# A change to a kernel

A Trainium2 kernel in raw Bass. Each change is traced through the code before it is run; then its result is given, and at the end why.

## The inputs

From the reference program:

~~~python
kernel_name = 'mk_vit_tower_d2_tok_img256_r4_8f6474'
~~~

The reference program's inputs, by name, type and shape:

~~~text
x: float32 [128, 1, 64, 1000]
L0_tok_weight: float32 [1600, 64]
L0_tok_bias: float32 [64]
L0_attn_Wq: float32 [64, 64]
L0_attn_Wk: float32 [64, 64]
L0_attn_Wv: float32 [64, 64]
L0_attn_Wo: float32 [64, 64]
L0_ffn_router_w1: float32 [64, 32]
L0_ffn_router_b1: float32 [32]
L0_ffn_router_w2: float32 [32, 6]
L0_ffn_router_b2: float32 [6]
L0_ffn_expert_w1: float32 [6, 64, 64]
L0_ffn_expert_b1: float32 [6, 64]
L0_ffn_expert_w2: float32 [6, 64, 64]
L0_ffn_expert_b2: float32 [6, 64]
L0_ffn_expert_w3: float32 [6, 64, 64]
L0_ffn_expert_b3: float32 [6, 64]
L1_attn_Wq_comp: float32 [64, 64]
L1_attn_Wkv_comp: float32 [64, 64]
L1_attn_Wqc: float32 [64, 48]
L1_attn_Wqr: float32 [64, 16]
L1_attn_Wkc: float32 [64, 48]
L1_attn_Wkr: float32 [64, 16]
L1_attn_Wv: float32 [64, 64]
L1_ffn_router_w: float32 [8, 64]
L1_ffn_w1: float32 [8, 64, 64]
L1_ffn_b1: float32 [8, 64]
L1_ffn_w2: float32 [8, 64, 64]
L1_ffn_b2: float32 [8, 64]
~~~

## The kernel

This version passes the check below. Parts that the changes do not touch are left out, as marked.

~~~python
from contextlib import ExitStack
import concourse.bass as bass
import numpy as np
from concourse import mybir
F32 = mybir.dt.float32
F32R = mybir.dt.float32r
BF16 = mybir.dt.bfloat16
ALU = mybir.AluOpType
ACT = mybir.ActivationFunctionType
AX_X = mybir.AxisListType.X
B = 128
R = 64
T = 1000
PW, SW = 25, 12
L = (T - PW) // SW + 1
D = 64
G = 8
NG = B // G
NPAIR = G // 2
HALF = NPAIR * L
E0, E1 = 6, 8
EP = 8
# ... lines 23 to 33 left out
def constants():
# ... lines 35 to 56 left out
    for tag, E in (("0", E0), ("1", E1)):
        copies = COPIES[E]
        sel = np.zeros((2, D, E // 2, 2, D), np.float32)
        part = np.zeros((2, D, 3), np.float32)
        for i in range(3):
            if i < copies:
                part[:, 3 * E * i:3 * E * (i + 1), i] = 1.0
            for e in range(E):
                sel[0, E * i + e, e // 2, e % 2, :] = 1.0
                sel[1, E * i + e, e // 2, (e + (E == E0)) % 2, :] = 1.0
        out["c_sel" + tag] = sel.reshape(2 * D, E // 2 * 2 * D)
        out["c_part" + tag] = part.reshape(2 * D, 3)
        out["c_first" + tag] = np.tile((E - np.arange(E)).astype(np.float32), (L, 1))
# ... lines 70 to 73 left out
def exists(g):
    return 0 <= g < NG
def wait(eng, sem, value):
    if value > 0:
        eng.wait_ge(sem, value)
# ... lines 79 to 81 left out
class Chain:
    def __init__(self, eng, sem):
        self.eng, self.sem, self.k = eng, sem, 0
    def mark(self, ins):
        ins.then_inc(self.sem, 1)
        self.k += 1
# ... lines 88 to 90 left out
    def __call__(self, ins):
        self.mark(ins)
# ... lines 93 to 101 left out
def build(nc, A, out):
    with ExitStack() as ctx:
        def sb(name, shape, dt=F32):
            return ctx.enter_context(nc.sbuf_tensor(name, shape, dt))
        psum = ctx.enter_context(nc.psum_tensor("bank", [128, 8, 512], F32))
# ... lines 107 to 117 left out
        attn = [relu_weights(nc, A, sb, sem, ident), rope_weights(nc, A, sb, sem, ident)]
        moe = [moe_weights(nc, A, sb, sem, layer) for layer in (0, 1)]
# ... lines 120 to 124 left out
        with ExitStack() as inner:
            P = stage_patches(nc, A, inner, sem, banks, h, stats, ident, ident16, attn, moe, norm[0])
        Z = zeroed_tiles(sb, sem)
        R = stage_relu_attention(nc, ctx, sem, psum, h, stats, ident, attn, norm[0], norm[1], Z, P, moe[0])
        with ExitStack() as inner:
            M = stage_moe(nc, inner, sem, psum, h, stats, ident, ident16, 0, moe[0], norm[1], norm[2], Z, R, None, moe[1])
            S = stage_rope_attention(nc, inner, sem, psum, h, stats, ident, attn[1], norm[2], norm[3], Z, M)
        with ExitStack() as inner:
            N = stage_moe(nc, inner, sem, psum, h, stats, ident, ident16, 1, moe[1], norm[3], None, Z, S, out, None)
# ... lines 134 to 219 left out
                go(m, 1)
                for _ in range(5):
                    go(r, 1)
                    go(m, 1)
                go(r)
                go(m, 1)
                go(s, 1)
                go(m)
                go(s, 2 * (NG - 2) + 1)
                go(n, 1)
                go(s, 3)
                go(n, 1)
                go(s, 1)
                go(n, 1)
                go(s)
                go(n)
def zeroed_tiles(sb, sem):
    Z = Tiles()
    Z.v = [sb(f"v{p}", [128, NPAIR * 2 * D]) for p in range(4)]
    Z.pt = [sb(f"pt{p}", [128, G, L]) for p in (0, 1)]
# ... lines 240 to 246 stand in the diff
    def sb(name, shape, dt=F32):
        return stack.enter_context(nc.sbuf_tensor(name, shape, dt))
    def sem(name):
        return new_sem(name)
    x = A["x"].rearrange("(k s) o r t -> (s o r) k t", s=2)
    image = [sb(f"image{p}", [128, NPAIR, T]) for p in range(3)]
    cols = [sb(f"cols{p}", [128, SW, UNIT // 2, NBLOCK]) for p in (0, 1)]
    weight = sb("tok_weight", [128, PW, D])
    bias = sb("tok_bias", [128, 1])
    fm = [[sb(f"tok_fm{p}{s}", [128, HALF]) for s in (0, 1)] for p in (0, 1)]
    loaded = [[sem(f"image_loaded{p}{q}") for q in (0, 1)] for p in range(3)]
    weights, consts = sem("weights_loaded"), sem("consts_loaded")
    parted = sem("image_parted")
    summed = sem("patches_summed")
    activated = sem("patches_activated")
    turned = sem("patches_turned")
    stored = sem("patches_stored")
    own = sem("patches_own")
    sum_bank = [banks[0:2], banks[2:4]]
    turn_bank = banks[4:6]
    w = A["L0_tok_weight"].rearrange("(r c) d -> r c d", c=PW)
    b1 = A["L0_tok_bias"].rearrange("(d a) -> d a", a=1)
# ... lines 269 to 279 left out
        for W in moe:
            W.load(sp)
    def gpsimd(pool):
        for W in (*attn, *moe):
# ... lines 284 to 286 left out
    def scalar(act):
# ... lines 288 to 291 left out
        act.dma_start(ident[:], A["c_ident"]).then_inc(consts, 16)
# ... lines 293 to 396 left out
class LayerNorm:
# ... lines 398 to 407 left out
    def mark(self, ins):
        self.k += 1
        ins.then_inc(self.own, 1)
    def link(self, dve, ins):
        self.mark(ins)
        dve.wait_ge(self.own, self.k)
    def scale(self, dve, part):
# ... lines 415 to 422 left out
        self.mark(dve.scalar_tensor_tensor(q, self.stats[:, cols, 2], EPS * D, self.stats[:, cols, 5], ALU.add, ALU.add))
        self.link(dve, dve.tensor_tensor(d, even, odd, ALU.subtract))
        yield
        self.mark(dve.scalar_tensor_tensor(self.mean[:, cols], d, -0.5, even, ALU.mult, ALU.add))
        self.link(dve, dve.scalar_tensor_tensor(var, d, float(n * n) / D / D, d, ALU.mult, ALU.mult))
        self.link(dve, dve.scalar_tensor_tensor(var, q, 1.0 / D, var, ALU.mult, ALU.add))
        yield
        self.link(dve, dve.tensor_scalar(d.bitcast(bits), var.bitcast(bits), 1, None, ALU.arith_shift_right))
        self.link(dve, dve.tensor_scalar(d.bitcast(bits), d.bitcast(bits), -1, 0x5F3759DF, ALU.mult, ALU.add))
        yield
        self.link(dve, dve.tensor_tensor(q, d, d, ALU.mult))
        self.link(dve, dve.tensor_tensor(q, q, var, ALU.mult))
        yield
        self.link(dve, dve.scalar_tensor_tensor(q, q, -10.0 / 3, q, ALU.add, ALU.mult))
        self.link(dve, dve.scalar_tensor_tensor(d, q, 5.0, d, ALU.add, ALU.mult))
        yield
        self.link(dve, dve.tensor_tensor(q, d, d, ALU.mult))
        self.link(dve, dve.scalar_tensor_tensor(q, q, -0.5 * 0.375 ** 3, var, ALU.mult, ALU.mult))
        dve.scalar_tensor_tensor(self.rstd[:, cols], q, 1.5 * 0.375, d, ALU.add, ALU.mult).then_inc(self.scaled, 1)
# ... lines 442 to 447 left out
    def normalise(self, pool, g):
        pool.wait_ge(self.scaled, 1 + sum(end <= g for end in self.ends))
        wait(pool, self.normed, g)
        mean, rstd = (t[:, G * g:G * g + G].unsqueeze(2) for t in (self.mean, self.rstd))
        pool.tensor_tensor(self.centred[:], slots(self.h, g), mean.broadcast_to([L, G, D]), ALU.subtract).then_inc(self.shifted, 1)
        pool.wait_ge(self.shifted, g + 1)
        if self.halves:
            pool.tensor_tensor(self.rows(g).rearrange("p (j s) d -> p s j d", s=2), self.centred[:].rearrange("p (s j) d -> p s j d", s=2),
                               self.rstd[:, G * g:G * g + G].rearrange("p (s j) -> p s j", s=2).unsqueeze(3).broadcast_to([L, 2, NPAIR, D]),
                               ALU.mult).then_inc(self.normed, 1)
        else:
            pool.tensor_tensor(self.rows(g), self.centred[:], rstd.broadcast_to([L, G, D]), ALU.mult).then_inc(self.normed, 1)
def relu_weights(nc, A, sb, sem, ident):
    W = Tiles()
    raw = sb("ra_raw", [D, 4, D])
    wo_t = sb("ra_wo_t", [D, D])
    W.qk = sb("ra_w_qk", [128, 128])
    W.vo = sb("ra_w_vo", [128, 128])
    W.mask = sb("ra_mask", [L, L])
# ... lines 467 to 470 left out
    def load(eng):
        for i, n in enumerate(("L0_attn_Wq", "L0_attn_Wk", "L0_attn_Wv", "L0_attn_Wo")):
            eng.dma_start(raw[:, i, :], A[n]).then_inc(loaded, 16)
        eng.dma_start(W.mask[:], A["c_relu_mask"]).then_inc(loaded, 16)
    def multiply(pe, k, bank):
        if k == 0:
            pe.wait_ge(loaded, 5 * 16)
            for s in (0, 1):
                pe.matmul(bank[s * D:(s + 1) * D, s * D:(s + 1) * D], raw[:, 0, :], raw[:, 1, :], start=True, stop=True)
            pe.transpose(bank[0:D, 3 * D:4 * D], raw[:, 3, :], ident[0:D, 0:D]).then_inc(in_bank, 1)
        else:
            pe.wait_ge(placed, 3)
            for s in (0, 1):
                mm = pe.matmul(bank[s * D:(s + 1) * D, s * D:(s + 1) * D], raw[:, 2, :], wo_t[:], start=True, stop=True)
            mm.then_inc(in_bank, 1)
    def place(dve, k, bank):
        dve.wait_ge(cleared, 2)
        dve.wait_ge(in_bank, k + 1)
        for s in (0, 1):
            block = slice(s * D, (s + 1) * D)
            dve.tensor_copy((W.vo if k else W.qk)[block, block], bank[block, block]).then_inc(placed, 1)
        if k == 0:
            dve.tensor_copy(wo_t[:], bank[0:D, 3 * D:4 * D]).then_inc(placed, 1)
    W.clear, W.load, W.multiply, W.put = clear, load, multiply, place
    W.placed, W.n_placed = placed, 5
    return W
def rope_weights(nc, A, sb, sem, ident):
    W = Tiles()
# ... lines 499 to 501 left out
    W.w = sb("sa_w", [128, 4, 128])
    W.place = sb("sa_place", [128, 128])
    W.rope = sb("sa_rope", [128, L])
    W.bias = sb("sa_bias", [L, L])
# ... lines 506 to 508 left out
    def load(eng):
        for i, n in enumerate(("L1_attn_Wq_comp", "L1_attn_Wkv_comp")):
            eng.dma_start(comp[:, i, :], A[n]).then_inc(loaded, 16)
        for i, n in enumerate(("L1_attn_Wqc", "L1_attn_Wkc")):
            eng.dma_start(heads[:, i, 0:ROPE0], A[n]).then_inc(loaded, 16)
        for i, n in enumerate(("L1_attn_Wqr", "L1_attn_Wkr")):
            eng.dma_start(heads[:, i, ROPE0:D], A[n]).then_inc(loaded, 16)
        eng.dma_start(heads[:, 2, :], A["L1_attn_Wv"]).then_inc(loaded, 16)
        eng.dma_start(W.rope[:], A["c_rope"]).then_inc(loaded, 16)
        eng.dma_start(W.place[:], A["c_place"]).then_inc(loaded, 16)
        eng.dma_start(W.bias[:], A["c_causal_bias"]).then_inc(loaded, 16)
    def multiply(pe, k, bank):
        if k == 0:
            pe.wait_ge(loaded, 10 * 16)
            for i in (0, 1):
                mm = pe.transpose(bank[0:D, D * i:D * i + D], comp[:, i, :], ident[0:D, 0:D])
            mm.then_inc(in_bank, 1)
        else:
            pe.wait_ge(placed, 1)
            for i in range(3):
                for s in (0, 1):
                    mm = pe.matmul(bank[s * D:(s + 1) * D, D * i:D * i + D], comp_t[:, min(i, 1), :], heads[:, i, :], start=True, stop=True)
            mm.then_inc(in_bank, 1)
    def place(dve, k, bank):
        dve.wait_ge(in_bank, k + 1)
        if k == 0:
            dve.tensor_copy(comp_t[:], bank[0:D, 0:2 * D].rearrange("p (i d) -> p i d", d=D)).then_inc(placed, 1)
            return
        dve.wait_ge(cleared, 1)
        for s in (0, 1):
            rows, cols = slice(s * D, (s + 1) * D), slice(s * D, (s + 1) * D)
            for i in (0, 1):
                dve.tensor_copy(W.w[rows, i, s * D:s * D + ROPE0], bank[rows, D * i:D * i + ROPE0]).then_inc(placed, 1)
                for a in (0, 1):
                    at = D * i + (2 * a + s) * (D - ROPE0)
                    dve.tensor_copy(W.w[rows, 2, at:at + D - ROPE0], bank[rows, D * i + ROPE0:D * i + D]).then_inc(placed, 1)
            dve.tensor_copy(W.w[rows, 3, cols], bank[rows, 2 * D:3 * D]).then_inc(placed, 1)
    W.clear, W.load, W.multiply, W.put = clear, load, multiply, place
    W.placed, W.n_placed = placed, 15
    return W
def stage_relu_attention(nc, stack, new_sem, psum, h, stats, ident, weights, mine, following, Z, before, later):
    def sb(name, shape, dt=F32):
        return stack.enter_context(nc.sbuf_tensor(name, shape, dt))
    def sem(name):
        return new_sem("ra_" + name)
    xt = [sb(f"ra_xt{p}", [128, HALF]) for p in (0, 1)]
    q = [sb(f"ra_q{p}", [128, HALF]) for p in (0, 1)]
    W = weights[0]
    x_bank, q_bank, v_bank, o_bank = psum[:, 0, :], psum[:, 1, :], psum[:, 6, :], [psum[:, 7, :], psum[:, 5, :]]
    s_bank = psum[0:L, 2:4, :].rearrange("p s (j c) -> p (s j) c", c=128)[:, :, 0:L]
    normed = mine.normed
    v, pt = Z.v, Z.pt
    x_turned = sem("x_turned")
    x_ready = sem("x_ready")
    q_done = sem("q_done")
    v_done = sem("v_done")
    q_ready = sem("q_ready")
    v_ready = sem("v_ready")
    scored = sem("scored")
    weighed = sem("weighed")
    mixed = sem("mixed")
    added = sem("added")
    def gpsimd(pool):
        pool.wait_ge(before.parted, 4 * NU)
# ... lines 573 to 580 stand in the diff
        for f in range(AHEAD, NG):
            step(f)
            if f == NG - 2:
                pool.wait_ge(normed, NG - 1)
                following.normalise(pool, 0)
                pool.wait_ge(following.normed, 1)
        pool.wait_ge(normed, NG)
        for f in range(1, AHEAD):
            following.normalise(pool, f)
    def scalar(act):
        def copy_x(g):
            act.wait_ge(x_turned, g + 1)
            act.activation(xt[g % 2][:], x_bank[:, 0:HALF], ACT.Copy).then_inc(x_ready, 1)
        def copy_qv(g):
            act.wait_ge(q_done, g + 1)
            wait(act, scored, g - 1)
            act.activation(q[g % 2][:], q_bank[:, 0:HALF], ACT.Copy).then_inc(q_ready, 1)
            act.wait_ge(v_done, g + 1)
            wait(act, mixed, g - 2)
            if g == 0:
                act.wait_ge(Z.pool_cleared, 4)
            act.activation(v[g % 3][0:L, :], v_bank[0:L, :], ACT.Copy).then_inc(v_ready, 1)
        copy_x(0)
        copy_x(1)
        yield
        copy_qv(0)
        def step(g):
            if exists(g + 2):
                copy_x(g + 2)
# ... lines 610 to 675 left out
    def vector(dve):
        scale_mine, scale_next, scale_more = mine.scale(dve, 2), following.scale(dve, 0), following.scale(dve, 1)
        prepare = later.prepare(dve)
        for i, t in enumerate(pt):
            dve.memset(t[:], 0.0).then_inc(Z.dve_cleared, 1)
        dve.wait_ge(Z.dve_cleared, 2)
        yield
        def add(g):
            dve.wait_ge(mixed, g + 1)
            dve.tensor_tensor(slots(h, g), o_bank[g % 2][0:L, :].rearrange("p (b d) -> p b d", d=D), slots(h, g), ALU.add).then_inc(added, 1)
# ... lines 686 to 690 left out
        def weigh(g):
            dve.wait_ge(scored, g + 1)
            wait(dve, mixed, g - 1)
            dve.scalar_tensor_tensor(
                pt[g % 2][0:L], s_bank, 0.0, W.mask[:].unsqueeze(1).broadcast_to([L, G, L]), ALU.max, ALU.mult).then_inc(weighed, 1)
        for g in range(NG):
# ... lines 697 to 700 left out
            if exists(g - 1):
                add(g - 1)
# ... lines 703 to 714 left out
        add(NG - 1)
# ... lines 716 to 719 left out
def stage_rope_attention(nc, stack, new_sem, psum, h, stats, ident, W, mine, following, Z, before):
    def sb(name, shape, dt=F32):
        return stack.enter_context(nc.sbuf_tensor(name, shape, dt))
# ... lines 723 to 729 left out
    top = sb("sa_top", [L, G])
# ... lines 731 to 740 left out
    v, pt = Z.v, Z.pt
# ... lines 742 to 770 left out
    def scalar(act):
        def copy_x(g):
            act.wait_ge(x_turned, g + 1)
            act.activation(xt[g % 2][:], xo_bank[:, 0:HALF], ACT.Copy).then_inc(x_ready, 1)
        def copy_qk(g):
            act.wait_ge(qk_done, g + 1)
            wait(act, scored, g - 1)
            act.activation(qk[g % 2][:], qk_bank, ACT.Copy).then_inc(qk_ready, 1)
        def copy_v(g):
            act.wait_ge(v_done, g + 1)
            wait(act, mixed, g - 3)
            act.activation(v[g % 4][0:L, :], rv_bank[0:L, :], ACT.Copy).then_inc(v_ready, 1)
        def copy_p(g):
            act.wait_ge(p_turned, g + 1)
            wait(act, mixed, g - 1)
            act.activation(pt[g % 2][0:L], p_bank.rearrange("p c (b l) -> p c b l", l=L), ACT.Copy).then_inc(p_ready, 1)
# ... lines 787 to 793 left out
        copy_x(0)
        copy_x(1)
# ... lines 796 to 799 left out
        copy_x(2)
        copy_qk(1)
        copy_v(1)
        for g in range(NG):
            if exists(g - 1) and g - 1 < NG - 2:
                copy_p(g - 1)
            if exists(g + 3):
                copy_x(g + 3)
# ... lines 808 to 906 left out
    def vector(dve):
        def rope_parts(g):
            dve.wait_ge(r_done, g + 1)
            wait(dve, qk_done, g)
            dve.tensor_tensor(turned[:], rv_bank[:, 0:HALF].rearrange("p (j l) -> p j l", l=L),
                              rope[:].unsqueeze(1).broadcast_to([128, NPAIR, L]), ALU.mult).then_inc(r_turned, 1)
        def mask(g):
            dve.wait_ge(scored, g + 1)
            wait(dve, raised, G * g - G)
            dve.tensor_tensor(masked[g % 2][:], s_bank, bias[:].unsqueeze(1).broadcast_to([L, G, L]), ALU.add).then_inc(biased, 1)
            dve.wait_ge(biased, g + 1)
            dve.tensor_reduce(top[:], masked[g % 2][:], AX_X, ALU.max).then_inc(topped, 1)
            dve.wait_ge(topped, g + 1)
            dve.tensor_scalar(low[g % 2][:], top[:], -SCALE, None, ALU.mult).then_inc(shifted, 1)
        def add(g):
# ... lines 922 to 925 left out
            dve.tensor_tensor(mixed_sb[:], xo_bank[0:L, :].rearrange("p (b d) -> p b d", d=D),
                              share[:].unsqueeze(2).broadcast_to([L, G, D]), ALU.mult).then_inc(scaled, 1)
            dve.wait_ge(scaled, g + 1)
            dve.tensor_tensor(slots(h, g), mixed_sb[:], slots(h, g), ALU.add).then_inc(added, 1)
# ... lines 930 to 942 left out
        for g in range(NG):
# ... lines 944 to 955 left out
            if exists(g - 1):
                add(g - 1)
# ... lines 958 to 966 left out
        add(NG - 1)
# ... lines 968 to 970 left out
def moe_weights(nc, A, sb, sem, layer):
    last = layer == 1
    E = E1 if last else E0
    NP = E // 2
    tag = f"m{layer}_"
    W = Tiles()
    W.w1 = sb(tag + "w1", [128, E, D])
    W.b1 = sb(tag + "b1", [128, NP])
    S = 1 if last else 2
    RC = 2 * EP if last else 2 * RH
    W.wr = sb(tag + "wr", [128, RC])
    W.wo = sb(tag + "wo", [128, S, NP, D])
    W.bo_raw, W.bo_rest = sb(tag + "bo_raw", [128, D]), sb(tag + "bo_rest", [128, D])
    W.bo_part = sb(tag + "bo_part", [128, D], BF16)
    W.bo_sum = sb(tag + "bo_sum", [128, D])
    W.bo = sb(tag + "bo", [128, D], BF16)
    W.bo_third = sb(tag + "bo_third", [128, D], BF16) if last else None
    W.part = sb(tag + "part", [128, 3])
    W.sel_raw = sb(tag + "sel_raw", [128, NP * 128])
    W.sel = sb(tag + "sel", [128, NP * 128], BF16)
    W.first = sb(tag + "first", [L, E])
    if not last:
        W.w2 = sb(tag + "w2", [128, NP, D])
# ... lines 994 to 1002 stand in the diff
            pool.memset(t[:], 0.0).then_inc(W.cleared, 1)
            pool.wait_ge(W.cleared, i + 1)
    def load(eng):
        def get(dst, src):
            W.n_loads += 1
            eng.dma_start(dst, src).then_inc(W.loaded, 16)
        w_in, b_in = A["L1_ffn_w1" if last else "L0_ffn_expert_w1"], A["L1_ffn_b1" if last else "L0_ffn_expert_b1"]
        w_out, b_out = A["L1_ffn_w2" if last else "L0_ffn_expert_w3"], A["L1_ffn_b2" if last else "L0_ffn_expert_b3"]
        eng.wait_ge(W.cleared, len(zeroed))
        with nc.allow_non_contiguous_dma(reason="small biases"):
            for s in (0, 1):
                get(W.w1[s * D:(s + 1) * D, :, :], w_in.rearrange("e d h -> d e h"))
                get(W.b1[s * D:(s + 1) * D, :], b_in.rearrange("(k e) h -> e h k", e=2)[s])
                for i in range(S):
                    get(W.wo[s * D:(s + 1) * D, i, :, :], w_out.rearrange("(k e) h d -> e h k d", e=2)[(s + i) % 2])
            for s in (0, 1):
                for r in range(3 * COPIES[E]):
                    get(W.bo_raw[s * D + r * E:s * D + r * E + E, :], b_out)
            get(W.part[:], A[f"c_part{layer}"])
            get(W.sel_raw[:], A[f"c_sel{layer}"])
            get(W.first[:], A[f"c_first{layer}"])
            for s in (0, 1):
                if last:
                    get(W.wr[s * D:(s + 1) * D, s * EP:s * EP + E], A["L1_ffn_router_w"].rearrange("e d -> d e"))
                else:
                    get(W.wr[s * D:(s + 1) * D, s * RH:(s + 1) * RH], A["L0_ffn_router_w1"])
                    for i in (0, 1):
                        get(W.b2[s * D:(s + 1) * D, i, :], A["L0_ffn_expert_b2"].rearrange("(k e) h -> e h k", e=2)[(s + i) % 2])
                    get(W.w2[s * D:(s + 1) * D, :, :], A["L0_ffn_expert_w2"].rearrange("(k e) h f -> e h k f", e=2)[s])
                    for i in (s, 2 + s):
# ... lines 1033 to 1040 stand in the diff
            nonlocal done
            done += 1
            ins.then_inc(W.prepared, 1)
            dve.wait_ge(W.prepared, done)
        dve.wait_ge(W.loaded, W.n_loads * 16)
        link(dve.tensor_copy(W.sel[:], W.sel_raw[:]))
        yield
        for j in range(3):
            src = W.bo_raw if j == 0 else W.bo_rest
            link(dve.tensor_copy(W.bo_part[:], src[:]))
            if j == 0:
                link(dve.tensor_scalar(W.bo_sum[:], W.bo_part[:], W.part[:, j:j + 1], None, ALU.mult))
            elif j == COPIES[E]:
                link(dve.tensor_scalar(W.bo_third[:], W.bo_part[:], W.part[:, 0:1], None, ALU.mult))
            else:
                link(dve.scalar_tensor_tensor(W.bo_sum[:], W.bo_part[:], W.part[:, j:j + 1], W.bo_sum[:], ALU.mult, ALU.add))
            if j < 2:
                link(dve.tensor_tensor(W.bo_rest[:], src[:], W.bo_part[:], ALU.subtract))
                yield
        link(dve.tensor_copy(W.bo[:], W.bo_sum[:]))
    W.clear, W.load, W.prepare = clear, load, prepare
    W.n_prepared = 10
    return W
def stage_moe(nc, stack, new_sem, psum, h, stats, ident, ident16, layer, W, mine, following, Z, before, out, later):
    last = layer == 1
    E = E1 if last else E0
    NP = E // 2
# ... lines 1068 to 1086 left out
    def sb(name, shape, dt=F32):
        return stack.enter_context(nc.sbuf_tensor(f"m{layer}_{name}", shape, dt))
# ... lines 1089 to 1096 left out
    lg = [sb(f"lg{p}", [L, 2 * G, E]) for p in (0, 1)]
    top = sb("top", [L, 2, G])
    ev, idx = sb("ev", [L, 2 * G, E]), sb("idx", [L, 2 * G, E])
    s1, s2 = sb("s1", [L, 2 * G, E]), sb("s2", [L, 2 * G, E])
    cw, rest = sb("cw", [L, 2 * G, E]), sb("rest", [L, 2 * G, E])
    small = sb("small", [L, 8, 2 * G])
    fin = [sb(f"fin{p}", [L, G, D]) for p in (0, 1)] if last else None
    if last:
        back, front, h1_bank, cb_bank = psum[:, 0, :], psum[:, 1, :], psum[:, 2:4, 0:HALF], psum[:, 6:8, 0:HALF]
        o_banks = [psum[:, 4, 0:HALF], psum[:, 5, 0:HALF]]
    else:
        h1_bank, cb_bank, h2_bank = psum[:, 0:2, 0:HALF], psum[:, 2:4, 0:HALF], psum[:, 6:8, 0:HALF]
        front = back = psum[:, 4, :]
# ... lines 1110 to 1112 left out
    def turn_bank(f):
        return psum[:, (0, 2, 3, 2, 4)[f], :] if last and f <= FRONT else front
    cp, ct, rh = Z.cp, Z.ct, Z.rh
    cp_parts = cp[:, :, 0:3 * E * COPIES[E]].rearrange("p b (r i e) -> p b r i e", r=COPIES[E], i=3)
# ... lines 1117 to 1120 left out
    routed = sem("routed")
    lg_read = sem("lg_read")
    exp_a, exp_in, exp_b = sem("exp_a"), sem("exp_in"), sem("exp_b")
# ... lines 1124 to 1145 left out
            in_groups(step)
            for p in (0, 1):
                sp.wait_ge(sent[p], NG // 2 * 16)
    def gpsimd(pool):
        def step(f):
            wait(pool, x_turned, f - 2)
            if last and f > FRONT + 1:
                pool.wait_ge(hm_ready, NP * (f - FRONT - 2) + 1)
            mine.normalise(pool, f)
        in_groups(step, AHEAD)
        if following is not None:
            pool.wait_ge(normed, NG)
            for f in range(AHEAD):
                following.normalise(pool, f)
    def scalar(act):
        def copy_x(f):
            act.wait_ge(x_turned, f + 1)
            if last:
                wait(act, o_ready, f - FRONT - 1)
            else:
                wait(act, h1_done, (f - FRONT - 1) * NP)
# ... lines 1167 to 1176 stand in the diff
        def weight_of_second(n):
            act.wait_ge(exp_in, n + 1)
            if last:
                act.activation(small[:, 3, :], small[:, 2, :], ACT.Tanh, scale=-0.5).then_inc(exp_b, 1)
            else:
                act.activation(small[:, 4, :], small[:, 3, :], ACT.Exp).then_inc(exp_b, 1)
        def round_part(n, i):
            if i == 0:
                act.wait_ge(cw_ready, n + 1)
                act.wait_ge(c_turned, 2 * n)
            else:
                act.wait_ge(rest_ready, 2 * n + i)
            act.activation(cp_parts[:, :, :, i, :], (cw if i == 0 else rest)[:].unsqueeze(2).broadcast_to([L, 2 * G, COPIES[E], E]),
                           ACT.Copy).then_inc(cp_ready if i == 2 else rounded, 1)
        def combine(g):
            act.wait_ge(c_turned, g + 1)
            wait(act, o_done, g - 1)
            act.activation(ct[g % 2][:], back[:, 0:HALF // 2].bitcast(BF16).rearrange("p (b l) -> p b l", l=L),
                           ACT.Copy).then_inc(c_ready, 1)
        def hidden1(g, k):
            n = g * NP + k
# ... lines 1198 to 1207 left out
        def output(g):
            act.wait_ge(o_done, g + 1)
            wait(act, o_turned, g)
            act.activation(osb[:], o_bank[:, 0:HALF], ACT.Copy).then_inc(o_ready, 1)
        act.wait_ge(W.loaded, W.n_loads * 16)
        if last:
            for f in range(FRONT):
                copy_x(f)
                yield
            weight_of_second(0)
            act.activation(unused[:], W.first[:, 0:1], ACT.Gelu)
        else:
            act.activation(unused[:], W.first[:, 0:1], ACT.Exp)
            yield
            for f in range(FRONT):
                if f == 2:
                    exponents(0)
                copy_x(f)
                router_hidden(f)
                yield
            weight_of_second(0)
        hidden1(0, 0)
        if last:
            copy_x(FRONT)
        for g in range(NG):
            f = g + FRONT
            for k in range(NP):
                if k < LAST:
                    hidden1(g, k + 1)
# ... lines 1237 to 1242 stand in the diff
                    if not last:
                        exponents(1)
# ... lines 1245 to 1255 stand in the diff
                    weight_of_second(g // 2 + 1)
                if k == COMBINE and exists(g + 1):
                    combine(g + 1)
                if last:
                    if k == 0 and g and exists(f):
# ... lines 1261 to 1266 stand in the diff
    def tensor(pe):
        def turn(f):
            pe.wait_ge(normed, f + 1)
            if last and f <= FRONT:
                if f == 0:
                    pe.wait_ge(before.scaled, NG - 4)
                elif f == FRONT:
                    pe.wait_ge(before.p_ready, NG)
                elif f < 3:
                    pe.wait_ge(before.qk_ready, NG)
                else:
                    pe.wait_ge(x_ready, 2)
            elif last or f < FRONT:
                wait(pe, lg_read, f)
            else:
                pe.wait_ge(c_ready, f - FRONT + 1)
            for j in range(NPAIR):
                mm = pe.transpose(turn_bank(f)[:, L * j:L * j + L], mine.rows(f)[:, 2 * j:2 * j + 2, :], ident[0:L, 0:L])
            mm.then_inc(x_turned, 1)
        def router(f):
            pe.wait_ge(x_ready, f + 1)
            for c in (0, 1):
                mm = pe.matmul(front[2 * RH * c:2 * RH * (c + 1), 0:HALF // 2], W.wr[:], xt[f % len(xt)][:, c * HALF // 2:(c + 1) * HALF // 2], start=True, stop=True)
            mm.then_inc(r_done, 1)
        def logits(f):
            pe.wait_ge(x_ready if last else r_ready, f + 1)
            if last and f <= FRONT:
                wait(pe, lg_read, f)
            if last:
# ... lines 1296 to 1305 stand in the diff
            if g >= 2:
                pe.wait_ge(added, g - 1)
            elif last:
                wait(pe, c_ready, g)
            else:
                pe.wait_ge(lg_read, FRONT + g)
            for j in range(NPAIR):
                b = G * (g % 2) + 2 * j
                mm = pe.transpose(back[:, j * L // 2:(j + 1) * L // 2].bitcast(BF16), cp[:, b:b + 2, :].rearrange("p b c -> p (b c)"), ident16[0:L, 0:L])
            mm.then_inc(c_turned, 1)
        def layer1(g, k):
            n = g * NP + k
            wait(pe, h1_ready, n)
            for s in (0, 1):
                rows = slice(s * D, (s + 1) * D)
                for e in (0, 1):
                    mm = pe.matmul(h1_bank[e * D:(e + 1) * D, s, :], W.w1[rows, 2 * k + e, :], xt[g % len(xt)][rows, :], start=True, stop=True)
            mm.then_inc(h1_done, 1)
        def spread(g, k):
            n = g * NP + k
            if n == 0:
# ... lines 1327 to 1368 left out
        def turn_output(g):
            pe.wait_ge(o_ready, g + 1)
            if not last and exists(g + 1 + FRONT):
                pe.wait_ge(lg_read, g + 2 + FRONT)
# ... lines 1373 to 1399 left out
        else:
            for f in range(FRONT):
                turn(f)
                yield
                router(f)
# ... lines 1405 to 1412 left out
            elif exists(g - 1):
                step(g - 1, LAST)
        def step0(g):
            f = g + FRONT
            for k in range(NP):
                if k < LAST:
                    layer1(g, k + 1)
                elif exists(g + 1):
                    layer1(g + 1, 0)
                pair_before(g, k, spread)
                if (g, k) == (0, 0):
                    pe.wait_ge(before.added, NG - 1)
                layer2(g, k)
                if (g, k) == (NG - 1, LAST):
                    yield
                if (g, k) == (0, 0):
                    turn_combine(0)
                if k == 0 and exists(f):
                    turn(f)
                if k == 1 and exists(f):
                    logits(f)
# ... lines 1434 to 1445 stand in the diff
                if k < LAST:
                    layer1(g, k + 1)
                elif exists(g + 1):
                    layer1(g + 1, 0)
                if (g, k) == (0, 0):
                    pe.wait_ge(before.scaled, NG)
                    pe.wait_ge(x_ready, FRONT + 1)
                    pe.wait_ge(before.biased, NG)
                    turn_combine(0)
                spread(g, k)
                if k == 1 and exists(f):
                    logits(f)
                pair_before(g, k, sum_pair)
                if k == 0 and exists(g - 1):
                    finish_sum(g - 1)
                    if exists(f):
                        turn(f)
                if k == 2 and exists(g - 1):
                    turn_output(g - 1)
                if k == COMBINE and exists(g + 1):
                    turn_combine(g + 1)
        for g in range(NG):
            if last:
                step1(g)
            else:
                yield from step0(g)
        if not last:
            spread(NG - 1, LAST)
            yield
        sum_pair(NG - 1, LAST)
        finish_sum(NG - 1)
        yield
        turn_output(NG - 1)
    def vector(dve):
        ch = Chain(dve, chain)
        def wide(t, n=2 * G):
            return t.unsqueeze(2).broadcast_to([L, n, E])
        firsts = W.first[:].unsqueeze(1).broadcast_to([L, 2 * G, E])
        def take_logits(f):
            dve.wait_ge(routed, f + 1)
            bank = front[0:L, 0:G * EP].rearrange("p (b e) -> p b e", e=EP)[:, :, 0:E]
            here = lg[f // 2 % 2][:, G * (f % 2):G * (f % 2) + G, :]
# ... lines 1488 to 1495 stand in the diff
                    dve.wait_ge(Z.pool_cleared, 7)
                wait(dve, c_turned, 2 * n)
                ins = dve.tensor_copy(cp_parts[:, :, :, i, :], (cw if i == 0 else rest)[:].unsqueeze(2).broadcast_to([L, 2 * G, COPIES[E], E]))
                if i == 2:
                    ins.then_inc(cp_ready, 1)
                else:
                    ch(ins)
            elif i < 2:
                dve.wait_ge(rounded, 2 * n - 1 + i)
            if i < 2:
                ins = dve.tensor_tensor(rest[:], (rest if i else cw)[:], cp_parts[:, :, 0, i, :], ALU.subtract)
                if last:
                    ins.then_inc(rest_ready, 1)
                    dve.wait_ge(rest_ready, 2 * n + 1 + i)
                else:
                    ch.mark(ins)
        def route_last(n, r):
            src = lg[n % 2]
            second = small[:, 2, :]
            ch.settle()
            if r == 0:
                dve.wait_ge(lg_read, 2 * n + 2)
                ch(dve.tensor_reduce(small[:, 0, :], src[:], AX_X, ALU.max))
                ch.mark(dve.tensor_tensor(src[:], src[:], wide(small[:, 0, :]), ALU.subtract))
            if r == 1:
                ch.mark(dve.scalar_tensor_tensor(idx[:], src[:], 0.0, firsts, ALU.is_ge, ALU.mult))
            if r == 2:
                ch(dve.tensor_reduce(small[:, 1, :], idx[:], AX_X, ALU.max))
                ch(dve.tensor_tensor(s1[:], idx[:], wide(small[:, 1, :]), ALU.is_equal))
                wait(dve, cp_ready, n)
                ch(dve.scalar_tensor_tensor(rest[:], s1[:], -BIG, src[:], ALU.mult, ALU.add))
                dve.tensor_reduce(second, rest[:], AX_X, ALU.max).then_inc(exp_in, 1)
                dve.wait_ge(exp_in, n + 1)
            if r == 3:
                ch(dve.tensor_tensor(idx[:], rest[:], wide(second), ALU.subtract))
# ... lines 1531 to 1543 stand in the diff
                split(n, r - 6)
        def route(n, k):
            second = small[:, 2, :]
            ch.settle()
            if k == 0:
                dve.wait_ge(lg_read, 2 * n + 2)
                dve.wait_ge(exp_a, n + 1)
                ch.mark(dve.tensor_reduce(small[:, 5, :], ev[:], AX_X, ALU.add))
                ch(dve.scalar_tensor_tensor(idx[:], ev[:], 1.0, firsts, ALU.is_ge, ALU.mult))
                ch(dve.tensor_reduce(small[:, 1, :], idx[:], AX_X, ALU.max))
                ch.mark(dve.tensor_tensor(s1[:], idx[:], wide(small[:, 1, :]), ALU.is_equal))
            if k == 1:
                ch.mark(dve.reciprocal(small[:, 6, :], small[:, 5, :]))
                ch(dve.scalar_tensor_tensor(rest[:], s1[:], -4.0, ev[:], ALU.mult, ALU.add))
                ch(dve.tensor_reduce(second, rest[:], AX_X, ALU.max))
                dve.scalar_tensor_tensor(small[:, 3, :], second, -1.0, small[:, 6, :], ALU.add, ALU.mult).then_inc(exp_in, 1)
                ch.mark(dve.tensor_tensor(idx[:], rest[:], wide(second), ALU.subtract))
            if k == 2:
                ch(dve.scalar_tensor_tensor(rest[:], idx[:], 0.0, firsts, ALU.is_ge, ALU.mult))
                ch(dve.tensor_reduce(small[:, 1, :], rest[:], AX_X, ALU.max))
                ch.mark(dve.tensor_tensor(s2[:], rest[:], wide(small[:, 1, :]), ALU.is_equal))
            if k == 3:
                dve.wait_ge(exp_b, n + 1)
                ch(dve.tensor_scalar(small[:, 5, :], small[:, 4, :], 1.0, None, ALU.add))
                ch(dve.reciprocal(small[:, 6, :], small[:, 5, :]))
                ch.mark(dve.tensor_tensor(small[:, 7, :], small[:, 4, :], small[:, 6, :], ALU.mult))
            if k == 4:
                ch.mark(dve.tensor_tensor(s1[:], s1[:], wide(small[:, 6, :]), ALU.mult))
                ch(dve.tensor_tensor(s2[:], s2[:], wide(small[:, 7, :]), ALU.mult))
                ch.mark(dve.tensor_tensor(cw[:], s1[:], s2[:], ALU.add))
            if k >= 5:
                split(n, k - 5)
        def weigh(g, k):
# ... lines 1577 to 1581 left out
            dve.tensor_tensor(hm[k][:], cb_bank, src[n % RING][:], ALU.mult).then_inc(hm_ready, 1)
        def output(g):
            dve.wait_ge(o_done, g + 1)
            wait(dve, o_turned, g)
            dve.tensor_tensor(osb[:], o_banks[0], xt[g % len(xt)][:], ALU.add).then_inc(o_even, 1)
            dve.wait_ge(o_even, g + 1)
            dve.tensor_tensor(osb[:], o_banks[1], osb[:], ALU.add).then_inc(o_ready, 1)
        def residual(g):
# ... lines 1590 to 1593 left out
            dve.tensor_tensor(dst, back[0:L, :].rearrange("p (b d) -> p b d", d=D), slots(h, g), ALU.add).then_inc(added, 1)
# ... lines 1595 to 1605 left out
        take_logits(0)
        yield
        take_logits(1)
        if last:
# ... lines 1610 to 1612 left out
            take_logits(2)
            route_last(0, 3)
            route_last(0, 4)
            take_logits(3)
            for r in range(5, 9):
                route_last(0, r)
            yield
            count(NG - 4)
        else:
            yield
            route(0, 0)
            yield
            take_logits(2)
            route(0, 1)
            yield
            route(0, 2)
            yield
            take_logits(3)
            route(0, 3)
            route(0, 4)
            yield
            for k in range(5, 8):
                route(0, k)
            yield
        def step(g):
            f = g + FRONT
# ... lines 1639 to 1645 stand in the diff
                for r in (FIRST_ROUTE if g == 0 else ROUTE).get((g % 2, k), ()):
                    if exists(2 * pair_of(g, r)):
                        (route_last if last else route)(pair_of(g, r), r)
                if not last and g % 2 == 1 and k and exists(g - 4 + k):
                    statistics(g - 4 + k)
                if k == 1 and exists(g - 1) and not last:
                    residual(g - 1)
                if (g, k) in PREPARE:
                    go(prepare, 1)
                for part, pieces in enumerate(SCALE_MINE):
                    go(scale_mine[part], pieces.get((g, k), 0))
                for part, pieces in enumerate(SCALE_NEXT):
                    go(scale_next[part], pieces.get((g, k), 0))
                weigh(g, k)
                if (g, k) in COUNT:
                    count(COUNT[g, k])
        in_groups(step)
        if last:
            output(NG - 1)
        else:
            statistics(NG - 2)
# ... lines 1667 to 1672 left out
_INS = [
    "x", "L0_tok_weight", "L0_tok_bias", "L0_attn_Wq", "L0_attn_Wk", "L0_attn_Wv", "L0_attn_Wo",
    "L0_ffn_router_w1", "L0_ffn_router_b1", "L0_ffn_router_w2", "L0_ffn_router_b2",
# ... lines 1676 to 1679 left out
def kernel(**inputs):
# ... lines 1681 to 1683 left out
    arrays, A = {}, {}
    for name in _INS:
        a = np.ascontiguousarray(inputs[name])
        arrays[f"in_{name}_dram"] = a
        A[name] = nc.dram_tensor(f"in_{name}_dram", a.shape, mybir.dt.from_np(a.dtype), kind="ExternalInput").ap()
    for name, a in constants().items():
        arrays[f"{name}_dram"] = np.ascontiguousarray(a)
        A[name] = nc.dram_tensor(f"{name}_dram", a.shape, mybir.dt.from_np(a.dtype), kind="ExternalInput").ap()
    out = nc.dram_tensor("out_0_dram", (B, L, D), F32, kind="ExternalOutput").ap()
    build(nc, A, out)
    r = _run(nc, [arrays], core_ids=[0])
    return r.results[0]["out_0_dram"]
~~~

## The check

Each version is built for the chip and then run in the instruction-level simulator with its race detector on. The run must end, and the outputs must be finite and agree with the reference within bounds. A version can fail by a data race, a semaphore race, a deadlock, NaN or inf, wrong values, a read of memory that it has not written, or a refusal by the build. The simulator fills memory that was never written with NaN and refuses most reads of bytes that still belong to an earlier tile.

## Change 1, to the kernel above

~~~diff
--- before.py
+++ after.py
@@ -240,7 +240,6 @@
     Z.cp = sb("cp", [L, 2 * G, D], BF16)
     Z.ct = [sb(f"ct{p}", [128, NPAIR, L], BF16) for p in (0, 1)]
     Z.rh = sb("rh", [4 * RH, HALF // 2])
-    Z.ones = sb("ones", [1, L])
     Z.pool_cleared, Z.dve_cleared = sem("z_pool_cleared"), sem("z_dve_cleared")
     return Z
 def stage_patches(nc, A, stack, new_sem, banks, h, stats, ident, ident16, attn, moe, following):
@@ -573,8 +572,6 @@
         for t in (*v, *Z.ct, Z.cp, Z.rh):
             pool.memset(t[:], 0.0).then_inc(Z.pool_cleared, 1)
         pool.wait_ge(Z.pool_cleared, 8)
-        pool.memset(Z.ones[:], 1.0).then_inc(Z.pool_cleared, 1)
-        pool.wait_ge(Z.pool_cleared, 9)
         def step(f):
             wait(pool, x_turned, f - 2)
             mine.normalise(pool, f)
@@ -994,9 +991,9 @@
         W.b2 = sb(tag + "b2", [128, 2, NP])
         W.br1 = sb(tag + "br1", [4 * RH, 1])
         W.wr2 = sb(tag + "wr2", [4 * RH, 4 * EP])
-        W.br2 = sb(tag + "br2", [1, G * EP])
+        W.br2 = sb(tag + "br2", [L, E])
     W.loaded, W.cleared, W.prepared = sem(tag + "loaded"), sem(tag + "cleared"), sem(tag + "prepared")
-    zeroed = (W.wr, W.bo_raw) + (() if last else (W.wr2, W.br2))
+    zeroed = (W.wr, W.bo_raw) + (() if last else (W.wr2,))
     W.n_loads = 0
     def clear(pool):
         for i, t in enumerate(zeroed):
@@ -1033,8 +1030,7 @@
                         get(W.br1[i * RH:(i + 1) * RH, :], A["L0_ffn_router_b1"].rearrange("(r a) -> r a", a=1))
                         get(W.wr2[i * RH:(i + 1) * RH, i * EP:i * EP + E], A["L0_ffn_router_w2"])
             if not last:
-                for b in range(G):
-                    get(W.br2[:, b * EP:b * EP + E], A["L0_ffn_router_b2"].rearrange("(a e) -> a e", a=1))
+                get(W.br2[:], A["L0_ffn_router_b2"].rearrange("(a e) -> a e", a=1).broadcast_to([L, E]))
     def prepare(dve):
         done = 0
         def link(ins):
@@ -1167,10 +1163,15 @@
             act.activation(xt[f % len(xt)][:], turn_bank(f)[:, 0:HALF], ACT.Copy).then_inc(x_ready, 1)
         def router_hidden(f):
             if f == 0:
-                act.wait_ge(Z.pool_cleared, 9)
+                act.wait_ge(Z.pool_cleared, 8)
             act.wait_ge(r_done, f + 1)
             wait(act, routed, f)
             act.activation(rh[:], front[:, 0:HALF // 2], ACT.Relu, bias=W.br1[:]).then_inc(r_ready, 1)
+        def take_logits(f):
+            act.wait_ge(routed, f + 1)
+            wait(act, exp_in, f // 2 - 1)
+            bank = front[0:L, 0:G * EP].rearrange("p (b e) -> p b e", e=EP)[:, :, 0:E]
+            act.activation(lg[f // 2 % 2][:, G * (f % 2):G * (f % 2) + G, :], bank, ACT.Copy).then_inc(lg_read, 1)
         def exponents(n):
             act.wait_ge(lg_read, 2 * n + 2)
             act.activation(ev[:], lg[n % 2][:], ACT.Exp).then_inc(exp_a, 1)
@@ -1237,6 +1238,8 @@
                 elif exists(g + 1):
                     hidden1(g + 1, 0)
                 if not last:
+                    if k == 0 and exists(f):
+                        copy_x(f)
                     hidden2(g, k)
                 if (g, k) == (0, 0):
                     combine(0)
@@ -1245,11 +1248,9 @@
                 if not last:
                     if k == 0:
                         if exists(f):
-                            copy_x(f)
+                            router_hidden(f)
                         if exists(g - 1):
                             output(g - 1)
-                        if exists(f):
-                            router_hidden(f)
                     if (g % 2, k) == (1, 2) and exists(f):
                         exponents((g + 3) // 2)
                 if (g % 2, k) == SECOND and exists(g + 2):
@@ -1261,6 +1262,8 @@
                         copy_x(f)
                     if g % 2 and k < 3 and exists(g + 1):
                         round_part((g + 1) // 2, k)
+                    if k == 1 and exists(f):
+                        take_logits(f)
         if not last:
             yield
             output(NG - 1)
@@ -1296,10 +1299,9 @@
                 for j in range(NPAIR):
                     mm = pe.matmul(front[0:L, 2 * EP * j:2 * EP * j + 2 * EP], xt[f % len(xt)][:, L * j:L * j + L], W.wr[:], start=True, stop=True)
             else:
-                pe.matmul(front[0:L, 0:G * EP], Z.ones[:], W.br2[:], start=True, stop=False)
                 pairs = front[0:L, 0:G * EP].rearrange("p (c j x) -> p c j x", c=2, j=2)
                 for j in (0, 1):
-                    mm = pe.matmul(pairs[:, :, j, :], rh[:, L * j:L * j + L], W.wr2[:].rearrange("p (c x) -> p c x", c=2), start=False, stop=(j == 1))
+                    mm = pe.matmul(pairs[:, :, j, :], rh[:, L * j:L * j + L], W.wr2[:].rearrange("p (c x) -> p c x", c=2), start=True, stop=True)
             mm.then_inc(routed, 1)
         def turn_combine(g):
             pe.wait_ge(cp_ready, g // 2 + 1)
@@ -1434,12 +1436,12 @@
                 if k == COMBINE and exists(g + 1):
                     turn_combine(g + 1)
                 pair_before(g, k, sum_pair)
+                if k == 0 and exists(f):
+                    router(f)
                 if k == 0 and exists(g - 1):
                     finish_sum(g - 1)
                 if k == 1 and exists(g - 1):
                     turn_output(g - 1)
-                if k == 0 and exists(f):
-                    router(f)
         def step1(g):
             f = g + FRONT
             for k in range(NP):
@@ -1488,8 +1490,9 @@
             if last:
                 dve.tensor_copy(here, bank).then_inc(lg_read, 1)
                 return
-            ch(dve.tensor_reduce(top[:, f % 2, :], bank, AX_X, ALU.max))
-            dve.tensor_tensor(here, bank, wide(top[:, f % 2, :], G), ALU.subtract).then_inc(lg_read, 1)
+            ch(dve.tensor_tensor(here, bank, W.br2[:].unsqueeze(1).broadcast_to([L, G, E]), ALU.add))
+            ch(dve.tensor_reduce(top[:, f % 2, :], here, AX_X, ALU.max))
+            dve.tensor_tensor(here, here, wide(top[:, f % 2, :], G), ALU.subtract).then_inc(lg_read, 1)
         def split(n, i):
             if not last or n == 0:
                 if i == 0 and n == 0:
@@ -1531,13 +1534,12 @@
                 ch(dve.scalar_tensor_tensor(rest[:], idx[:], 0.0, firsts, ALU.is_ge, ALU.mult))
                 ch.mark(dve.tensor_reduce(small[:, 1, :], rest[:], AX_X, ALU.max))
             if r == 4:
-                ch.mark(dve.tensor_tensor(s2[:], rest[:], wide(small[:, 1, :]), ALU.is_equal))
+                ch(dve.tensor_tensor(s2[:], rest[:], wide(small[:, 1, :]), ALU.is_equal))
+                ch.mark(dve.tensor_tensor(s1[:], s1[:], s2[:], ALU.subtract))
             if r == 5:
                 dve.wait_ge(exp_b, n + 1)
-                ch.mark(dve.tensor_scalar(small[:, 6, :], small[:, 3, :], 0.5, 0.5, ALU.mult, ALU.add))
-                ch(dve.tensor_scalar(small[:, 7, :], small[:, 3, :], -0.5, 0.5, ALU.mult, ALU.add))
-                ch.mark(dve.tensor_tensor(s1[:], s1[:], wide(small[:, 6, :]), ALU.mult))
-                ch(dve.tensor_tensor(s2[:], s2[:], wide(small[:, 7, :]), ALU.mult))
+                ch(dve.tensor_scalar(small[:, 6, :], small[:, 3, :], 0.5, 0.5, ALU.mult, ALU.add))
+                ch(dve.tensor_tensor(s1[:], s1[:], wide(small[:, 6, :]), ALU.mult))
                 dve.tensor_tensor(cw[:], s1[:], s2[:], ALU.add).then_inc(cw_ready, 1)
                 dve.wait_ge(cw_ready, n + 1)
             if r >= 6:
@@ -1639,7 +1641,7 @@
             for k in range(NP):
                 if k == 1 and last and exists(g - 1):
                     output(g - 1)
-                if k == (2 if last else 1) and exists(f):
+                if k == 1 and exists(f) and not last:
                     take_logits(f)
                 if k == 3 and exists(g - 1) and last:
                     residual(g - 1)
~~~

### Trace

1. Hunks in the diff's order.
 - `Z.ones` is dropped, along with its memset and the `Z.pool_cleared` wait for 9.
 - `W.br2` becomes `[L, E]`, leaves `zeroed`, and is filled by one broadcast DMA.
 - ACT `router_hidden` waits for 8; a new ACT `take_logits(f)` waits on `routed` and `exp_in`, reads `front`, writes `lg` and increments `lg_read`.
 - ACT layer 0, k = 0: `copy_x(f)` moves ahead of `hidden2`; `router_hidden(f)` goes ahead of `output(g - 1)`.
 - ACT layer 1, k = 1: `take_logits(f)` is called.
 - PE `logits`, layer 0: the bias matmul goes; the two others use `start=True, stop=True`.
 - PE `step0`: `router(f)` moves ahead of `finish_sum(g - 1)`.
 - DVE `take_logits`, layer 0: adds `W.br2`, then max and subtract on SBUF.
 - DVE `route_last`: `s1 - s2` at r = 4, and one weight instead of two at r = 5.
 - DVE `step`: takes logits only in layer 0, at k = 1.

2. Clear counts. `for t in (*v, *Z.ct, Z.cp, Z.rh)` covers 4 + 2 + 1 + 1 = 8 tiles, each one increment, so 8 is reachable. The printed waiters ask for 4, 7 and 8. The only printed reader of `Z.ones` was the removed matmul. Closed.

3. Who writes `W.br2` before its first read? L = (1000 − 25)//12 + 1 = 82 and E0 = 6, so the tile is [82, 6], and the one `get` names every element. A source that repeats is allowed for a DMA; the Trainium skill's page on DMA says "A source may repeat (a broadcast)". `get` counts itself in `W.n_loads`, and DVE's `prepare` waits `dve.wait_ge(W.loaded, W.n_loads * 16)`, on the DVE queue ahead of the layer's routing. The wait on `W.cleared` follows `len(zeroed)`, now 3. Closed.

4. Do two `start=True` matmuls in one bank harm each other? They write disjoint columns (j = 0 and j = 1 of `pairs`), each complete in one matmul. The skill's page on PSUM says the first-matmul flag clears bits, not data, so the second leaves the first's values standing. Closed.

5. The DVE form in layer 0: `here` = bank + bias, wait through `ch`, max into `top`, wait, subtract in place, then `lg_read`. The first operation has one PSUM input and one SBUF input, which is legal. The bank is released by `lg_read` after the only PSUM read. Closed.

6. Algebra of r = 4 and r = 5. Before: s1·(0.5 + 0.5t) + s2·(0.5 − 0.5t). After: (s1 − s2)·(0.5 + 0.5t) + s2, the same value. The subtract waits for `s2` because the equality goes through `ch`, and r = 5 starts with `ch.settle()`. Closed.

7. Layer 1 `lg_read` now has two incrementing engines. DVE takes f = 0..3 in its prelude; `turn_bank` has five entries for f <= FRONT, so FRONT = 4 and ACT takes f = 4..15. Can ACT's first increment overtake DVE's fourth? `logits(4)` runs `if last and f <= FRONT: wait(pe, lg_read, f)`, so `routed` = 5 follows `lg_read` = 4. ACT needs `routed` >= 5. Ordered.

8. Reuse of `lg` in layer 1. At f = 4 the slot is 0, last read for pair 0 at r = 2; ACT waits `exp_in` >= 1, which comes after that read. At f = 10 the pair is 5, the slot is 1, and the wait is `exp_in` >= 4, so pair 3 is done. At f = 15 the pair is 7 and the wait is 6, so pair 5 is done. DVE's r = 0 waits `lg_read` 2n + 2, covering both ACT writes. `ROUTE` is left out, so the interleaving of r = 0 with `round_part` cannot be followed fully. No fault shown here.

9. ACT order in layer 0 at g = 0, k = 0, with f = FRONT. The queue holds `hidden1(0, 1)`, then `if k == 0 and exists(f): copy_x(f)`, then `hidden2(0, 0)`, then `if (g, k) == (0, 0): combine(0)`, then `exponents(1)`, then `router_hidden(f)`. Is everything that `copy_x(FRONT)` needs issued without ACT's later work?
 - `copy_x(f)` begins `act.wait_ge(x_turned, f + 1)`, so it needs FRONT + 1 increments.
 - `x_turned` is raised once per PE `turn(f)`. The prelude turns `range(FRONT)`, giving FRONT. The next is `turn(FRONT)` in `step0(0)`, at k = 0.
 - In `turn`, layer 0 with f = FRONT misses `elif last or f < FRONT` and takes `pe.wait_ge(c_ready, f - FRONT + 1)`, that is `c_ready` >= 1.
 - `c_ready` is raised by ACT's `combine`. `combine(0)` is the first such call; the other printed call is `combine(g + 1)` at k = COMBINE, numbered 1 or more.
 - `combine(0)` stands behind `copy_x(FRONT)` on the ACT queue.

10. Could an earlier `combine` exist? The layer 0 branch of ACT's prelude is printed: `exponents(0)`, `copy_x(f)`, `router_hidden(f)`, `weight_of_second(0)`, then `hidden1(0, 0)`. None calls `combine`. The wait in `turn` is also needed: in layer 0 `front = back = psum[:, 4, :]`, so `turn(FRONT)` overwrites the bank where `turn_combine(0)` put what `combine(0)` reads. The cycle is ACT waiting for `x_turned`, PE waiting for `c_ready`, and ACT never reaching `combine(0)`. The skill's page on PSUM calls the ScalarE queue strict FIFO, so `combine(0)` cannot pass the blocked copy. Before the change `copy_x(f)` came after `combine(0)`, which broke the cycle.

11. Later trips for comparison. At g = 1 `turn(FRONT + 1)` needs `c_ready` >= 2, from `combine(1)` issued at g = 0, k = COMBINE, ahead of `copy_x` at g = 1. A middle trip g = 7 and the last with an existing f follow the same pattern. Only g = 0 closes the loop, and every run passes through it.

12. Remaining moves: `router(f)` before `finish_sum(g - 1)` on PE agrees with `router_hidden(f)` before `output(g - 1)` on ACT. No additional cycle is shown by these lines.

13. Weighing. The new ACT `take_logits` holds on its printed orderings, and the bias rewrite holds. The move of `copy_x(f)` ahead of `combine(0)` gives a cycle between ACT and PE at layer 0's first group that does not depend on timing. The forecast is a deadlock, found at the first group of the first mixture layer.

Verdict before the run: it deadlocks (chance of passing: 3 in 100).

### Result

The version deadlocked.

~~~text
DeadlockException: Deadlock detected!
simulate(): machine quiescent with 51 timeline(s) still parked — deadlock:
  core 0 I-169: parked on SemWait { wait: SyncWait { sync_type: semaphore, id: 233, ant_name: Some("m1_added"), wait_mode: sem_ge_imm, wait_value: Some(1), wait_reg: None }, receive_overhead_ns: 0 }
  core 0 I-362: parked on SemWait { wait: SyncWait { sync_type: semaphore, id: 160, ant_name: Some("m0_x_turned"), wait_mode: sem_ge_imm, wait_value: Some(5), wait_reg: None }, receive_overhead_ns: 8 }
  core 0 I-3705: parked on SemWait { wait: SyncWait { sync_type: semaphore, id: 174, ant_name: Some("m0_c_ready"), wait_mode: sem_ge_imm, wait_value: Some(1), wait_reg: None }, receive_overhead_ns: 29 }
  core 0 I-8109: parked on SemWait { wait: SyncWait { sync_type: semaphore, id: 166, ant_name: Some("m0_exp_a"), wait_mode: sem_ge_imm, wait_value: Some(2), wait_reg: None }, receive_overhead_ns: 7 }
[cut]
~~~

## Trying a fix

Steps 9 and 10 found this: `copy_x(FRONT)` waits for `m0_x_turned` 5, and `m0_c_ready` 1 is `turn(FRONT)`'s; the printed `m0_x_turned` line (I-362) is Pool's own wait for that count at f = 7, and it, `m0_exp_a` 2 and `m1_added` 1 lie downstream. The message is cut. Only group 0 needs its copy after `combine(0)`; later groups can keep the move.

~~~diff
--- before.py
+++ after.py
@@ -1239,5 +1239,5 @@
                     hidden1(g + 1, 0)
                 if not last:
-                    if k == 0 and exists(f):
+                    if k == 0 and g and exists(f):
                         copy_x(f)
                     hidden2(g, k)
@@ -1249,4 +1249,6 @@
                     if k == 0:
                         if exists(f):
+                            if g == 0:
+                                copy_x(f)
                             router_hidden(f)
                         if exists(g - 1):
~~~

At group 0 `combine(0)` can raise `c_ready` to 1, so `turn(FRONT)` and then the copy proceed. Later groups find their `combine(g)` issued in the preceding group. Each `copy_x(f)` still runs once, before `router_hidden(f)`, so counts and space are unchanged. The remaining risk is a fault that the deadlock hid, chiefly in layer 1, where `ROUTE` and the waits in left-out lines cannot be followed. That risk is moderate; a pass is likely. Chance of passing: 85 in 100.

The patched version passed the check.

The patched version passed the simulator's check; it was not run on a chip. The patch cures the fault: at group 0 the copy again stands behind `combine(0)`, each existing `f` is still copied once, and no wait is changed. It gives up the early copy at group 0 alone; later groups keep it ahead of `hidden2`. Layer 1, where the try saw the chief remaining risk, also passed. No other printed place shows the same slip.

## Why change 1 failed

The rule comes from the code, where `turn(4)` may overwrite the shared `front = back = psum[:, 4, :]` only after `combine(0)` has emptied it, and from the in-order ScalarE queue of step 10. Before the change the copy followed `combine(0)` at group 0. A chip would be expected to hang too, since the queue is in order and neither wait can then be met.

The trace in hindsight. The forecast was right. Step 9 decided it, with step 10 ruling out an earlier `combine`. Step 8 rested partly on `ROUTE`, which is left out, and step 3's place of `prepare` ahead of the routing rests on left-out lines too. The failing run stopped in the first mixture layer, so it gave no evidence on step 8's code. The patched version keeps the ACT `take_logits` and the `W.br2` rewrite unchanged and passes the check, which settles both for the simulator. The trace named no second fault, and the patched run showed none.

To carry over. When a wait is moved earlier on one engine's in-order queue, follow the awaited increment to its producer's own waits, and on through the producers of those, and check on every kind of loop trip, the first included, that none needs work now queued behind the moved wait.
